# A change to a kernel

A Trainium2 kernel in Tile for eight cores. Each change is traced through the code before it is run; then its result is given, and at the end why.

## The inputs

From the reference program:

~~~python
kernel_name = 'mk_sandwich_d2_jaxref_r8_bdbc2e'
~~~

The reference program's inputs, by name, type and shape, before any split over the cores:

~~~text
L0_attn_hidden_states: bfloat16 [16, 256, 128]
L0_attn_Wq: bfloat16 [128, 128]
L0_attn_bq: bfloat16 [128]
L0_attn_Wk: bfloat16 [128, 128]
L0_attn_bk: bfloat16 [128]
L0_attn_Wv: bfloat16 [128, 128]
L0_attn_bv: bfloat16 [128]
L0_attn_Wo: bfloat16 [128, 128]
L0_attn_bo: bfloat16 [128]
L0_attn_ln_w: bfloat16 [128]
L0_attn_ln_b: bfloat16 [128]
L0_ffn_shared_w1: bfloat16 [512, 128]
L0_ffn_shared_w2: bfloat16 [128, 512]
L0_ffn_experts_w1: bfloat16 [8, 512, 128]
L0_ffn_experts_w2: bfloat16 [8, 128, 512]
L0_ffn_gate_w: bfloat16 [8, 128]
L1_attn_w_v: bfloat16 [128, 128]
L1_attn_b_v: bfloat16 [128]
L1_attn_w_wqk: bfloat16 [128, 256]
L1_attn_b_wqk: bfloat16 [256]
L1_attn_w_qk: bfloat16 [128, 256]
L1_attn_b_qk: bfloat16 [256]
L1_attn_w_out: bfloat16 [128, 128]
L1_attn_b_out: bfloat16 [128]
L1_attn_w_pos_embedding: bfloat16 [127]
L1_attn_pos_embedding: bfloat16 [511]
L1_ffn_Wr: bfloat16 [128, 16]
L1_ffn_Wg: bfloat16 [16, 128, 64]
L1_ffn_Wu: bfloat16 [16, 128, 64]
L1_ffn_Wd: bfloat16 [16, 64, 128]
L1_ffn_Sg: bfloat16 [128, 128]
L1_ffn_Su: bfloat16 [128, 128]
L1_ffn_Sd: bfloat16 [128, 128]
~~~

## The kernel

This version passes the check below.

~~~python
from itertools import zip_longest
import numpy as np
import concourse.bass as bass
import concourse.tile as tile
from concourse import mybir
F32 = mybir.dt.float32
BF = mybir.dt.bfloat16
ACT = mybir.ActivationFunctionType
OP = mybir.AluOpType
AX = mybir.AxisListType
PSUM = bass.MemoryType.PSUM
EPS = 1e-5
NB = 2
S = 256
D = 128
NH = 16
HD = 8
def input_shard_spec():
    eight = ("core_a", "core_b", "hbm")
    return {
        "L0_attn_hidden_states": (eight, None, None),
        "L0_ffn_experts_w1": (eight, None, None),
        "L0_ffn_experts_w2": (eight, None, None),
    }
def const_table():
    p = np.arange(128)
    bf = np.zeros((128, 384), np.float32)
    bf[p, p] = 1.0
    bf[0, 128:256] = 1.0
    bf[p, 256 + 127 - p] = 1.0
    words = (bf.view(np.uint32) >> 16).astype(np.uint16).view(np.float32)
    rest = np.zeros((128, 8), np.float32)
    rest[p, (p // HD) % 4] = 1.0
    rest[:, 4:6] = -0.5
    rest[:, 6] = EPS
    rest[:, 7] = EPS * EPS
    return np.concatenate([words, rest], axis=1)
class Net:
    def __init__(self, tc, ins, outs):
        self.tc, self.nc, self.outs = tc, tc.nc, outs
        self.starting, self.sides, self.rest, self.stT, self.loT = [], [], [None] * NB, [None] * NB, [None] * NB
        self.xT, self.G, self.CT, self.qk1 = [None] * NB, [None] * NB, [None] * NB, [None] * NB
        self.fill_from, self.xs, self.shift, self.fill = 3, [None] * NB, [None] * NB, []
        self.ins = {k: v[tuple(slice(None) for _ in v.shape)] for k, v in ins.items()}
    def load(self, cp):
        nc, ins = self.nc, self.ins
        t = lambda shape, dt, name: cp.tile(shape, dt, name=name)
        sync, act, gp = nc.sync, nc.scalar, nc.gpsimd
        self.x_bf = t([128, NB, 2, D], BF, "x_bf")
        xin = ins["L0_attn_hidden_states"]
        sync.dma_start(out=self.x_bf[:, 0], in_=xin[0].rearrange("(p i) d -> p i d", i=2))
        self.wqkv = t([128, 3, D], BF, "wqkv")
        self.cst = t([128, 200], F32, "cst")
        act.dma_start(out=self.cst[:], in_=nc.inline_tensor(const_table(), name="const_table")[:, :])
        self.lnwb = t([128, 2], BF, "lnwb")
        self.bqkv = t([128, 3 * D], BF, "bqkv")
        nc.vector.memset(self.bqkv[:], 0.0)
        sync.dma_start(out=self.lnwb[:, 0:1], in_=ins["L0_attn_ln_w"].unsqueeze(1))
        sync.dma_start(out=self.lnwb[:, 1:2], in_=ins["L0_attn_ln_b"].unsqueeze(1))
        for i, n in enumerate(("Wq", "Wk", "Wv")):
            sync.dma_start(out=self.wqkv[:, i], in_=ins["L0_attn_" + n][:, :])
        gp.dma_start(out=self.x_bf[:, 1], in_=xin[1].rearrange("(p i) d -> p i d", i=2))
        for i, n in enumerate(("bq", "bk", "bv")):
            sync.dma_start(out=self.bqkv[0:1, i * D:(i + 1) * D], in_=ins["L0_attn_" + n].unsqueeze(0))
        cb = self.cst[:].bitcast(BF)
        self.ident, self.row0, self.flip = cb[:, 0:128], cb[:, 128:256], cb[:, 256:384]
        self.maskf = self.cst[:, 192:196]
        self.nhalf = self.cst[:, 196:198]
        self.epsc = self.cst[:, 198:200]
        self.selm = t([128, 4, S], BF, "selm")
        gp.tensor_copy(self.selm[:], self.maskf.unsqueeze(2).broadcast_to([128, 4, S]))
        self.v1 = []
        for layer in range(2):
            row = []
            for b in range(NB):
                v = t([128, 2, NH, HD + 1], BF, f"v1_{layer}_{b}")
                gp.memset(v[:], 1.0)
                row.append(v)
            self.v1.append(row)
        self.vlh = [t([128, 2, NH, 2, HD + 1], BF, f"vlh{b}") for b in range(NB)]
        self.Cpad = [t([128, 2, 128], BF, f"Cpad{b}") for b in range(NB)]
        self.lnwbf = t([128, 2], F32, "lnwbf")
        nc.vector.tensor_copy(self.lnwbf[:], self.lnwb[:])
        self.bo = t([128, D], BF, "bo")
        sync.dma_start(out=self.bo[:], in_=ins["L0_attn_bo"].partition_broadcast(128))
        self.wo = t([128, D], BF, "wo")
        sync.dma_start(out=self.wo[:], in_=ins["L0_attn_Wo"][:, :])
        self.w1n = t([128, 2, 4, D], BF, "w1n")
        self.w2n = t([128, 2, 512], BF, "w2n")
        sync.dma_start(out=self.w1n[:, 0], in_=ins["L0_ffn_experts_w1"][0].rearrange("(p c) d -> p c d", c=4))
        sync.dma_start(out=self.w2n[:, 0], in_=ins["L0_ffn_experts_w2"][0])
        sync.dma_start(out=self.w1n[:, 1], in_=ins["L0_ffn_shared_w1"].rearrange("(p c) d -> p c d", c=4))
        sync.dma_start(out=self.w2n[:, 1], in_=ins["L0_ffn_shared_w2"][:, :])
        self.gw = t([128, D], BF, "gw")
        gp.memset(self.gw[:], 0.0)
        sync.dma_start(out=self.gw[0:8, :], in_=ins["L0_ffn_gate_w"][:, :])
        for b in range(NB):
            gp.memset(self.vlh[b][:], 0.0)
            gp.memset(self.Cpad[b][:], 0.0)
        self.selc = t([128, 8, 128], BF, "selc")
        gp.tensor_copy(self.selc[:].rearrange("p c (a f) -> p (c a) f", a=2), self.ident[:, 0:16].unsqueeze(2).broadcast_to([128, 16, 64]))
        self.wv1 = t([128, D], BF, "wv1")
        sync.dma_start(out=self.wv1[:], in_=ins["L1_attn_w_v"][:, :])
        self.wwqk = t([128, 2 * D], BF, "wwqk")
        sync.dma_start(out=self.wwqk[:], in_=ins["L1_attn_w_wqk"][:, :])
        self.wgqk = t([128, 2 * D], BF, "wgqk")
        sync.dma_start(out=self.wgqk[:], in_=ins["L1_attn_w_qk"][:, :])
        self.wout = t([128, D], BF, "wout")
        sync.dma_start(out=self.wout[:], in_=ins["L1_attn_w_out"][:, :])
        self.b1v = t([128, D], BF, "b1v")
        sync.dma_start(out=self.b1v[:], in_=ins["L1_attn_b_v"].partition_broadcast(128))
        self.b1o = t([128, D], BF, "b1o")
        sync.dma_start(out=self.b1o[:], in_=ins["L1_attn_b_out"].partition_broadcast(128))
        bq4 = t([128, 8], BF, "bq4")
        sync.dma_start(out=bq4[:, 0:2], in_=ins["L1_attn_b_wqk"].rearrange("(i p) -> p i", p=128))
        sync.dma_start(out=bq4[:, 2:4], in_=ins["L1_attn_b_qk"].rearrange("(i p) -> p i", p=128))
        sync.dma_start(out=bq4[:, 4:6], in_=ins["L1_attn_pos_embedding"][0:256].rearrange("(i p) -> p i", p=128))
        for h in range(2):
            sync.dma_start(out=bq4[h * 64:(h + 1) * 64, 6:7], in_=ins["L1_attn_w_pos_embedding"][0:64].unsqueeze(1))
        self.bq4r = bq4
        self.bq4 = t([128, 4], F32, "bq4f")
        self.posb = t([128, 3], F32, "posb")
        self.wr = t([128, 16], BF, "wr")
        sync.dma_start(out=self.wr[:], in_=ins["L1_ffn_Wr"][:, :])
        self.wg = t([128, 18, 64], BF, "wg")
        self.wu = t([128, 18, 64], BF, "wu")
        self.wd = t([128, 9, D], BF, "wd")
        for w, n, s in ((self.wg, "Wg", "Sg"), (self.wu, "Wu", "Su")):
            sync.dma_start(out=w[:, 16:18].rearrange("p a f -> p (a f)"), in_=ins["L1_ffn_" + s][:, :])
            sync.dma_start(out=w[:, 0:16], in_=ins["L1_ffn_" + n].rearrange("e d f -> d e f"))
        sync.dma_start(out=self.wd[:, 8], in_=ins["L1_ffn_Sd"][:, :])
        for h in range(2):
            sync.dma_start(out=self.wd[h * 64:(h + 1) * 64, 0:8],
                           in_=ins["L1_ffn_Wd"].rearrange("(c two) f d -> two f c d", two=2)[h])
        self.wt = [t([128, 2, 4, 128], BF, f"wt{e}") for e in range(2)]
        self.wall = t([128, 8, 2, 4, 128], BF, "wall")
        self.gwt = t([128, 8], BF, "gwt")
        self.rz = t([128, NB, 4, 32], F32, "rz")
        self.x1 = [t([128, 2, D], F32, f"xres{b}") for b in range(NB)]
    def prep_small(self):
        nc = self.nc
        ps = self.pp.tile([128, 128], BF, name="prep_ps", tag="ps1")
        nc.tensor.transpose(ps[:], self.gw[:], self.ident)
        nc.vector.tensor_copy(self.gwt[:], ps[:, 0:8])
        pf = self.pp.tile([128, 4], F32, name="flip_ps", tag="ps1")
        nc.tensor.matmul(pf[:, 0:3], self.flip, self.bq4r[:, 4:7], start=True, stop=True)
        nc.vector.tensor_copy(self.bq4[:], self.bq4r[:, 0:4])
        nc.vector.tensor_copy(self.posb[:, 0:1], pf[:, 1:2])
        nc.vector.tensor_copy(self.posb[:, 1:2], pf[:, 0:1])
        nc.vector.tensor_copy(self.posb[:, 2:3], pf[:, 2:3])
    def prep_w(self, e):
        nc = self.nc
        for half in range(2):
            ps = self.pp.tile([128, 4, 128], BF, name="prepw_ps", tag="ps1")
            for c in range(4):
                src = self.w2n[:, e].rearrange("p (q c) -> p c q", c=4)[:, c] if half else self.w1n[:, e, c]
                nc.tensor.transpose(ps[:, c], src, self.ident)
            nc.vector.tensor_copy(self.wt[e][:, half], ps[:])
    def prepare(self):
        yield 1.8
        self.prep_w(0)
        self.spread()
        yield 1.8
        self.prep_w(1)
        yield 1.8
        self.prep_small()
    def spread(self):
        with self.tc.collective(replica_groups=[list(range(8))], shared_outs=[self.wall[:]], sems=1) as cc:
            (recv,) = cc.sems
            flat = lambda a: a.rearrange("p a c q -> p (a c q)")
            cc.remote_dma_broadcast_einops(self.wall[:].rearrange("p r a c q -> p r (a c q)"), flat(self.wt[0][:]), remote_sem=recv, repeat="R p f -> S p R f")
            cc.wait_inc(recv, 16, acquire=[self.wall[:]])
    def weights(self, e, half):
        return self.wt[1][:, half] if e == 8 else self.wall[:, e, half]
    def stats(self, y, n, tag):
        nc, wp = self.nc, self.wp
        st = wp.tile([128, n, 6], F32, name="bnst", tag=tag + "st")
        mv = wp.tile([128, n, 2], F32, name="bnmv", tag=tag + "mv")
        for i in range(n):
            nc.vector.bn_stats(st[:, i], y[:, i])
        for i in range(n):
            nc.vector.bn_aggr(mv[:, i], st[:, i])
        return mv
    def rstd(self, mv, tag):
        nc, wp = self.nc, self.wp
        rs = wp.tile([128, 2], F32, name="rs", tag=tag + "rs")
        ve = wp.tile([128, 2], F32, name="ve", tag=tag + "ve")
        nc.vector.tensor_scalar(ve[:], mv[:, :, 1], EPS, None, OP.add)
        nc.gpsimd.tensor_tensor(rs[:], ve[:], self.nhalf, OP.pow)
        return rs
    def add_ln(self, b, y, x_in):
        nc, wp = self.nc, self.wp
        mv = self.stats(y, 2, "a")
        rs = self.rstd(mv, "a")
        for i in range(2):
            nc.vector.scalar_tensor_tensor(self.x1[b][:, i], y[:, i], rs[:, i:i + 1], x_in[:, i], OP.mult, OP.add)
        if self.shift[b] is None:
            self.shift[b] = wp.tile([128, 2], F32, name=f"shift{b}", bufs=1)
            nc.gpsimd.tensor_tensor(self.shift[b][:], mv[:, :, 0], rs[:], OP.mult)
        else:
            sh = wp.tile([128, 2], F32, name="sh", tag="sh")
            nc.gpsimd.tensor_tensor(sh[:], mv[:, :, 0], rs[:], OP.mult)
            nc.gpsimd.tensor_tensor(self.shift[b][:], self.shift[b][:], sh[:], OP.add)
    def ln(self, b):
        nc, wp = self.nc, self.wp
        mv = self.stats(self.x1[b], 2, "b")
        return mv, self.rstd(mv, "b")
    def attend(self, b, qT, kz, v1, bias=None, before=None, lag=3):
        nc = self.nc
        av = None
        todo = []
        state = {"first": True}
        def weigh(n):
            for kt, gp, jp, ex in todo[:n]:
                for gg in range(2):
                    for jj in range(2):
                        h = 4 * (2 * gp + gg) + 2 * jp + jj
                        for qt in range(2):
                            nc.tensor.matmul(av[:, qt, h], ex[:, gg, jj, qt * 128:(qt + 1) * 128], v1[:, kt, h],
                                             start=state["first"], stop=True, skip_group_check=True)
                            state["first"] = False
            del todo[:n]
        for c in range(8):
            kt, gp, jp = c // 4, c % 2, (c // 2) % 2
            sim = self.bp.tile([128, 2, 2, S], F32, name="sim", tag="big")
            for jj in range(2):
                for gg in range(2):
                    g, j = 2 * gp + gg, 2 * jp + jj
                    r = slice(32 * g, 32 * g + 32)
                    nc.tensor.matmul(sim[:, gg, jj], kz[r, j, kt * 128:(kt + 1) * 128], qT[r, :], start=True, stop=True)
            ex = self.wp.tile([128, 2, 2, S], BF, name="ex", tag="ex", bufs=6)
            nc.scalar.activation(ex[:], sim[:], ACT.Exp, bias=0.0 if bias is None else bias[:, kt:kt + 1])
            todo.append((kt, gp, jp, ex))
            if before is not None and c in before:
                before[c]()
            if c % 2 and c >= lag:
                if av is None:
                    av = self.pp.tile([128, 2, NH, HD + 1], F32, name="av", tag=f"ps{b}")
                weigh(2)
            yield 0.904
        self.rest[b] = lambda: (weigh(len(todo)), av)[1]
    def tick(self, dt):
        for side in self.sides:
            side[0] -= dt
        while self.sides:
            side = min(self.sides, key=lambda s: s[0])
            if side[0] > 0:
                break
            self.advance(side)
    def advance(self, side):
        with self.tc.high_priority(offset=400):
            dt = next(side[1], None)
        if dt is None:
            self.sides.remove(side)
        else:
            side[0] += dt
    def launch(self, gen):
        self.starting.append([0, gen])
    def run(self, main):
        for dt in main:
            self.tick(dt)
        for side in self.starting:
            self.sides.append(side)
            self.advance(side)
        self.starting = []
    def until(self, ready):
        while not ready():
            self.tick(max(0, min(s[0] for s in self.sides)))
    def normalise(self, av, rz, out):
        nc = self.nc
        nc.vector.reciprocal(rz, av[:, :, :, HD])
        nc.vector.tensor_tensor(out, av[:, :, :, 0:HD], rz.unsqueeze(3).broadcast_to([128, 2, NH, HD]), OP.mult)
    def transpose2(self, b, src, dst):
        nc = self.nc
        ps = self.pp.tile([128, 2, 128], BF, name="tp", tag=f"ps{b}")
        for i in range(2):
            nc.tensor.transpose(ps[:, i], src[:, i], self.ident)
        nc.vector.tensor_copy(dst, ps[:].rearrange("p i q -> p (i q)"))
    def start(self):
        nc, wp = self.nc, self.wp
        T = 4
        x = self.x_bf[:].rearrange("p b i d -> p (b i) d")
        st = wp.tile([128, T, 6], F32, name="st0", bufs=1)
        mv = wp.tile([128, T, 2], F32, name="mv0", bufs=1)
        rs = wp.tile([128, 2, T], F32, name="rs0", bufs=1)
        sd = wp.tile([128, 2, T], F32, name="sd0", bufs=1)
        dummy = wp.tile([128, 2], F32, name="dummy", bufs=1)
        nc.vector.memset(dummy[:], 0.0)
        nc.scalar.activation(dummy[:, 0:1], dummy[:, 1:2], ACT.Sqrt)
        self.L = wp.tile([128, T, D], F32, name="L", bufs=1)
        xi = wp.tile([128, T, D], BF, name="xi", bufs=1)
        self.qT0, self.kz0 = [None] * NB, [None] * NB
        def one(b):
            bs = slice(2 * b, 2 * b + 2)
            for i in (2 * b, 2 * b + 1):
                nc.vector.bn_stats(st[:, i], x[:, i])
                nc.vector.bn_aggr(mv[:, i], st[:, i])
            nc.scalar.activation(sd[:, 1, bs], mv[:, bs, 1], ACT.Sqrt, bias=self.epsc[:, 1:2], scale=1.0 + EPS)
            nc.scalar.activation(sd[:, 0, bs], mv[:, bs, 1], ACT.Sqrt, bias=self.epsc[:, 0:1])
            nc.vector.reciprocal(rs[:, 1, bs], sd[:, 1, bs])
            for i in (2 * b, 2 * b + 1):
                nc.vector.tensor_scalar(xi[:, i], x[:, i], mv[:, i, 0:1], rs[:, 1, i:i + 1], OP.subtract, OP.mult)
            yield
            xps = self.pp.tile([128, 2, 128], BF, name="xps", tag=f"ps{b}")
            for i in range(2):
                nc.tensor.transpose(xps[:, i], xi[:, 2 * b + i], self.ident)
            xT = wp.tile([128, S], BF, name="xT0")
            nc.vector.tensor_scalar(xT[:], xps[:].rearrange("p i q -> p (i q)"), self.lnwbf[:, 0:1], self.lnwbf[:, 1:2], OP.mult, OP.add)
            yield
            ss = wp.tile([128, 2, 32], F32, name="ss0")
            qk = wp.tile([128, 2, 2 * D], BF, name="qk0")
            qkv = self.bp.tile([128, 2, 512], F32, name="qkvps", tag="big")
            pss = [qkv[:, i, 0:3 * D] for i in range(2)]
            for i in range(2):
                nc.tensor.matmul(pss[i], self.row0, self.bqkv[:], start=True, stop=False)
            for i in range(2):
                nc.tensor.matmul(pss[i], xT[:, i * 128:(i + 1) * 128], self.wqkv[:].rearrange("p a d -> p (a d)"), start=False, stop=True)
            for i in range(2):
                sq = wp.tile([128, 2 * D], F32, name="sq0")
                nc.scalar.activation(sq[:], pss[i][:, 0:2 * D], ACT.Square)
                nc.vector.reduce_sum(ss[:, i], sq[:].rearrange("p (h d) -> p h d", d=HD), axis=AX.X)
            nrm = wp.tile([128, 2, 32], F32, name="nrm0")
            rn = wp.tile([128, 2, 32], F32, name="rn0")
            nc.scalar.activation(nrm[:], ss[:], ACT.Sqrt)
            nc.vector.reciprocal(rn[:], nrm[:])
            for i in range(2):
                nc.vector.scalar_tensor_tensor(qk[:, i].rearrange("p (h d) -> p h d", d=HD), rn[:, i].unsqueeze(2).broadcast_to([128, 32, HD]), 1e12,
                                               pss[i][:, 0:2 * D].rearrange("p (h d) -> p h d", d=HD), OP.min, OP.mult)
            for i in range(2):
                nc.scalar.copy(self.v1[0][b][:, i, :, 0:HD], pss[i][:, 2 * D:].rearrange("p (h d) -> p h d", d=HD))
            yield
            tps = self.pp.tile([128, 2, 2, 128], BF, name="qkT", tag=f"ps{b}")
            for a in range(2):
                for i in range(2):
                    nc.tensor.transpose(tps[:, a, i], qk[:, i, a * D:(a + 1) * D], self.ident)
            qT = wp.tile([128, S], BF, name=f"qT0_{b}", bufs=1)
            kz = wp.tile([128, 4, S], BF, name=f"kz0_{b}", bufs=1)
            nc.scalar.copy(qT[:], tps[:, 0].rearrange("p i q -> p (i q)"))
            kT = tps[:, 1].rearrange("p i q -> p (i q)")
            nc.vector.tensor_tensor(kz[:], kT.unsqueeze(1).broadcast_to([128, 4, S]), self.selm[:], OP.mult)
            self.qT0[b], self.kz0[b] = qT, kz
        for _ in zip_longest(*(one(b) for b in range(NB))):
            pass
        gp = nc.gpsimd
        nm = wp.tile([128, T], F32, name="nm0", bufs=1)
        self.Lh = wp.tile([128, T, D], BF, name="Lh", bufs=1)
        self.Ll = wp.tile([128, T, D], BF, name="Ll", bufs=1)
        nc.vector.reciprocal(rs[:, 0], sd[:, 0])
        gp.tensor_scalar(nm[:], mv[:, :, 0], -1.0, None, OP.mult)
        for i in range(T):
            gp.tensor_scalar(self.L[:, i], x[:, i], nm[:, i:i + 1], rs[:, 0, i:i + 1], OP.add, OP.mult)
            gp.tensor_tensor(self.L[:, i], self.L[:, i], self.bo[:], OP.add)
            gp.tensor_copy(self.Lh[:, i], self.L[:, i])
            gp.tensor_tensor(self.Ll[:, i], self.L[:, i], self.Lh[:, i], OP.subtract)
    def settle(self, b, stage, name):
        wp = self.wp
        yield 1.8
        av = self.rest[b]()
        st = wp.tile([128, 2, NH, HD], BF, name=f"state{name}", tag="state")
        self.normalise(av, self.rz[:, b, stage].rearrange("p (q h) -> p q h", q=2), st[:])
        yield 1.9
        sT = wp.tile([128, S], BF, name=f"stateT{name}", tag="stateT")
        self.transpose2(b, st[:].rearrange("p q h d -> p q (h d)"), sT[:])
        self.stT[b] = sT
        yield 0.7
    def l0_step(self, b, step):
        yield from self.attend(b, self.qT0[b], self.kz0[b], self.v1[0][b])
        self.launch(self.l0_after1(b) if step == 0 else self.l0_after2(b))
    def l0_after1(self, b):
        self.qT0[b] = None
        yield from self.settle(b, 0, "1")
        self.qT0[b] = self.stT[b]
    def l0_after2(self, b):
        nc = self.nc
        yield from self.settle(b, 1, "2")
        sT = self.stT[b]
        ops = self.pp.tile([128, 2, D], F32, name="ops", tag=f"ps{b}")
        for i in range(2):
            nc.tensor.matmul(ops[:, i], self.ident, self.Lh[:, 2 * b + i], start=True, stop=False)
            nc.tensor.matmul(ops[:, i], self.ident, self.Ll[:, 2 * b + i], start=False, stop=False)
            nc.tensor.matmul(ops[:, i], sT[:, i * 128:(i + 1) * 128], self.wo[:], start=False, stop=True)
        self.add_ln(b, ops, self.x_bf[:, b])
        yield from self.normed_T(b, True)
        self.l0_gate(b)
    def normed_T(self, b, split):
        nc, wp = self.nc, self.wp
        mv, rs = self.ln(b)
        hi = wp.tile([128, 2, D], BF, name="xhi", tag="xhi")
        xT = wp.tile([128, S], BF, name="xTn", tag="xTn")
        for i in range(2):
            nc.vector.tensor_scalar(hi[:, i], self.x1[b][:, i], mv[:, i, 0:1], rs[:, i:i + 1], OP.subtract, OP.mult)
        if split:
            nm = wp.tile([128, 2], F32, name="nmx", tag="nmx")
            xn = wp.tile([128, 2, D], F32, name="xn", tag="xn")
            nc.gpsimd.tensor_scalar(nm[:], mv[:, :, 0], -1.0, None, OP.mult)
            for i in range(2):
                nc.gpsimd.tensor_scalar(xn[:, i], self.x1[b][:, i], nm[:, i:i + 1], rs[:, i:i + 1], OP.add, OP.mult)
        yield 5.0 if split else 6.0
        ps = self.pp.tile([128, 2, 128], BF, name="xnps", tag=f"ps{b}")
        for i in range(2):
            nc.tensor.transpose(ps[:, i], hi[:, i], self.ident)
        if not split:
            nc.vector.tensor_copy(xT[:].rearrange("p (q i) -> p i q", i=2), ps[:])
            self.xT[b] = xT
            yield 0.7
            return
        nc.vector.tensor_copy(xT[:], ps[:].rearrange("p i q -> p (i q)"))
        self.xT[b] = xT
        lo = wp.tile([128, 2, D], BF, name="xlo", tag="xlo")
        loT = wp.tile([128, S], BF, name="xloT", tag="xloT")
        nc.vector.tensor_tensor(lo[:], xn[:], hi[:], OP.subtract)
        yield 0.9
        self.transpose2(b, lo, loT[:])
        self.loT[b] = loT
        yield 0.7
    def gate_logits(self, b, w, n):
        nc = self.nc
        ps = self.pp.tile([128, 2, n], F32, name="glps", tag=f"ps{b}")
        for i in range(2):
            for a, x in enumerate((self.xT[b], self.loT[b])):
                nc.tensor.matmul(ps[:, i], x[:, i * 128:(i + 1) * 128], w[:], start=(a == 0), stop=(a == 1))
        return ps
    def l0_gate(self, b):
        nc, wp = self.nc, self.wp
        lg = self.gate_logits(b, self.gwt, 8)
        m8 = wp.tile([128, 2, 8], F32, name="m8", tag="m8")
        mid = wp.tile([128, 2], F32, name="mid", tag="mid")
        th = wp.tile([128, 2, 8], F32, name="th8", tag="th8")
        G = wp.tile([128, 2, 8], F32, name="G", tag="G")
        for i in range(2):
            nc.vector.max(m8[:, i], lg[:, i])
        nc.vector.tensor_tensor(mid[:], m8[:, :, 0], m8[:, :, 1], OP.add)
        nc.vector.tensor_scalar(mid[:], mid[:], -0.5, None, OP.mult)
        for i in range(2):
            nc.scalar.activation(th[:, i], lg[:, i], ACT.Tanh, bias=mid[:, i:i + 1])
        nc.vector.tensor_scalar(th[:], th[:], 0.5, 0.5, OP.mult, OP.add)
        for i in range(2):
            nc.vector.scalar_tensor_tensor(G[:, i], lg[:, i], m8[:, i, 1:2], th[:, i], OP.is_ge, OP.mult)
        self.G[b] = G
    def l0_ffn(self, b):
        nc, wp = self.nc, self.wp
        xT = self.xT[b]
        acc = wp.tile([128, 2, D], F32, name="facc", tag="facc")
        todo = []
        def down(e, hs, yp):
            for i in range(2):
                for c in range(4):
                    nc.tensor.matmul(yp[:, i], hs[:, c, i * 128:(i + 1) * 128], self.weights(e, 1)[:, c], start=(c == 0), stop=(c == 3))
            if e == 8:
                nc.vector.tensor_copy(acc[:], yp[:])
            else:
                for i in range(2):
                    nc.vector.scalar_tensor_tensor(acc[:, i], yp[:, i], self.G[b][:, i, e:e + 1], acc[:, i], OP.mult, OP.add)
        for n, e in enumerate((8, 0, 1, 2, 3, 4, 5, 6, 7, None, None)):
            if e is not None:
                hp = self.fp.tile([128, 4, S], F32, name="hp", tag="hp")
                for c in range(4):
                    nc.tensor.matmul(hp[:, c], self.weights(e, 0)[:, c], xT[:], start=True, stop=True)
                hs = wp.tile([128, 4, S], BF, name="hs", tag="hs", bufs=4)
                nc.scalar.activation(hs[:], hp[:], ACT.Silu)
                todo.append((e, hs))
            if n > 1:
                yp = self.fp.tile([128, 2, D], F32, name="yp", tag="yp")
                if todo[0][0] != 8:
                    self.until(lambda: self.G[b] is not None)
                down(*todo.pop(0), yp)
            yield 1.07
        self.xT[b] = None
        self.launch(self.l1_pre(b, acc))
    def l1_pre(self, b, acc):
        nc, wp = self.nc, self.wp
        self.add_ln(b, acc, self.x1[b][:])
        yield from self.normed_T(b, False)
        xT = self.xT[b]
        v1, vlh = self.v1[1][b], self.vlh[b]
        qT, kz = [None, None], [None, None]
        for a, w in ((1, self.wwqk), (0, self.wgqk)):
            bi = 2 if a == 0 else 0
            pq = self.pp.tile([128, 2, S], F32, name="pq", tag=f"ps{b}")
            for c in (1, 0):
                nc.tensor.matmul(pq[:, c], w[:, c * D:(c + 1) * D], xT[:], start=True, stop=True)
            kb = wp.tile([128, S], BF, name="kb", tag=f"kb{a}")
            nc.vector.tensor_scalar(kb[:], pq[:, 1], self.bq4[:, bi + 1:bi + 2], None, OP.add)
            q = wp.tile([128, S], BF, name="q1", tag=f"q1{a}")
            nc.vector.tensor_scalar(q[:], pq[:, 0], self.bq4[:, bi:bi + 1], None, OP.add)
            k = wp.tile([128, 4, S], BF, name="k1", tag=f"k1{a}")
            nc.vector.tensor_tensor(k[:], kb[:].unsqueeze(1).broadcast_to([128, 4, S]), self.selm[:], OP.mult)
            qT[a], kz[a] = q, k
            if a == 1:
                yield 1.2
            if a == 1:
                vp = self.pp.tile([128, 2, D], F32, name="v1ps", tag=f"ps{b}")
                for i in range(2):
                    nc.tensor.matmul(vp[:, i], xT[:, i * 128:(i + 1) * 128], self.wv1[:], start=True, stop=True)
                for i in range(2):
                    nc.vector.tensor_tensor(v1[:, i, :, 0:HD], vp[:, i].rearrange("p (h d) -> p h d", d=HD),
                                            self.b1v[:].rearrange("p (h d) -> p h d", d=HD), OP.add)
                for hf in range(2):
                    hs = slice(hf * 64, (hf + 1) * 64)
                    nc.gpsimd.tensor_copy(vlh[hs, :, :, hf], v1[hs])
                yield 0.9
        self.qk1[b] = (qT, kz)
    def l1_attn(self, b):
        nc, wp = self.nc, self.wp
        qT, kz = self.qk1[b]
        v1, vlh = self.v1[1][b], self.vlh[b]
        exs = []
        for gp in range(2):
            sim = self.bp.tile([128, 2, 2, 4, 64], F32, name="wsim", tag="big")
            for i in range(2):
                for j in range(4):
                    for gg in range(2):
                        for hf in range(2):
                            r = slice(32 * (2 * gp + gg), 32 * (2 * gp + gg) + 32)
                            w0 = i * 128 + hf * 64
                            nc.tensor.matmul(sim[hf * 64:(hf + 1) * 64, gg, i, j], kz[1][r, j, w0:w0 + 64], qT[1][r, w0:w0 + 64],
                                             start=True, stop=True)
            ex = wp.tile([128, 2, 2, 4, 64], BF, name="wex", tag="wex")
            nc.scalar.activation(ex[:], sim[:], ACT.Exp, bias=self.posb[:, 2:3], scale=HD ** -0.5)
            exs.append(ex)
            yield 1.0
        wT = wp.tile([128, S], BF, name="wT", tag="wT")
        wst = wp.tile([128, 2, NH, HD], BF, name="wst", tag="wst")
        def weigh():
            wav = self.pp.tile([128, NH, 2, HD + 1], F32, name="wav", tag=f"ps{b}")
            for gp in range(2):
                for i in range(2):
                    for gg in range(2):
                        for j in range(4):
                            h = 4 * (2 * gp + gg) + j
                            nc.tensor.matmul(wav[64 * i:64 * i + 64, h], exs[gp][:, gg, i, j], vlh[:, i, h].rearrange("p a d -> p (a d)"),
                                             start=(gp + gg + j == 0), stop=True, skip_group_check=True)
            rzw = self.rz[:, b, 3].rearrange("p (f h) -> p h f", f=2)
            nc.vector.reciprocal(rzw, wav[:, :, :, HD])
            nc.vector.tensor_tensor(wst[:].rearrange("p f h d -> p h f d"), wav[:, :, :, 0:HD], rzw.unsqueeze(3).broadcast_to([128, NH, 2, HD]), OP.mult)
        def turn():
            wps = self.pp.tile([128, 2, 128], BF, name="wtp", tag=f"ps{b}")
            for f in range(2):
                nc.tensor.transpose(wps[:, f], wst[:, f].rearrange("p h d -> p (h d)"), self.ident)
            nc.vector.tensor_copy(wT[:].rearrange("p (i f q) -> p f i q", i=2, f=2), wps[:].rearrange("p f (i q) -> p f i q", i=2))
        yield from self.attend(b, qT[0], kz[0], v1, bias=self.posb, before={1: weigh, 4: turn}, lag=5)
        self.xT[b] = None
        self.launch(self.l1_after(b, wT))
    def l1_after(self, b, wT):
        nc, wp = self.nc, self.wp
        yield from self.settle(b, 2, "3")
        sT = self.stT[b]
        ops = self.pp.tile([128, 2, D], F32, name="ops1", tag=f"ps{b}")
        for i in range(2):
            nc.tensor.matmul(ops[:, i], self.row0, self.b1o[:], start=True, stop=False)
            for a, z in enumerate((wT, sT)):
                nc.tensor.matmul(ops[:, i], z[:].rearrange("p (q i) -> p i q", i=2)[:, i], self.wout[:], start=False, stop=(a == 1))
        self.add_ln(b, ops, self.x1[b][:])
        yield from self.normed_T(b, True)
        yield from self.l1_gate(b)
    def l1_gate(self, b):
        nc, wp = self.nc, self.wp
        lg = self.gate_logits(b, self.wr, 16)
        m8 = wp.tile([128, 2, 8], F32, name="m8b", tag="m8")
        nm = wp.tile([128, 2], F32, name="nm", tag="nm")
        th = wp.tile([128, 2, 16], F32, name="th16", tag="th16")
        zs = wp.tile([128, 2], F32, name="zs", tag="zs")
        mk = wp.tile([128, 2, 16], F32, name="mk", tag="mk")
        C = self.Cpad[b]
        for i in range(2):
            nc.vector.max(m8[:, i], lg[:, i])
        nc.vector.tensor_scalar(nm[:], m8[:, :, 0], -0.5, None, OP.mult)
        for i in range(2):
            nc.scalar.activation(th[:, i], lg[:, i], ACT.Tanh, bias=nm[:, i:i + 1], scale=0.5)
        for i in range(2):
            nc.vector.tensor_scalar(mk[:, i], lg[:, i], m8[:, i, 1:2], None, OP.is_ge)
        nc.vector.tensor_scalar(th[:], th[:], -0.5, 0.5, OP.mult, OP.add)
        nc.vector.reciprocal(th[:], th[:])
        nc.vector.tensor_scalar(th[:], th[:], -1.0, None, OP.add)
        nc.vector.reduce_sum(zs[:], th[:], axis=AX.X)
        nc.vector.tensor_tensor(mk[:], mk[:], th[:], OP.mult)
        nc.vector.reciprocal(zs[:], zs[:])
        nc.vector.tensor_tensor(C[:, :, 0:16], mk[:], zs[:].unsqueeze(2).broadcast_to([128, 2, 16]), OP.mult)
        yield 3.0
        CT = wp.tile([128, S], BF, name="CT", tag="CT")
        self.transpose2(b, C, CT[:])
        self.CT[b] = CT
    def l1_ffn(self, b, mine):
        nc, wp = self.nc, self.wp
        xT = self.xT[b]
        p = wp.tile([128, 9, S], BF, name="p1", tag="p1")
        h = wp.tile([128, 8, S], BF, name="h1", tag="h1")
        for (c0, c1) in ((8, 9), (0, 2), (2, 4), (4, 6), (6, 8)):
            n = c1 - c0
            gu = self.bp.tile([128, 2, 2, S], F32, name="gu", tag="big")
            for a, w in enumerate((self.wg, self.wu)):
                for c in range(c0, c1):
                    nc.tensor.matmul(gu[:, a, c - c0], w[:, 2 * c:2 * c + 2].rearrange("p a f -> p (a f)"), xT[:], start=True, stop=True)
            sg = wp.tile([128, 2, S], BF, name="sg", tag="sg", bufs=3)
            nc.scalar.activation(sg[:, 0:n], gu[:, 0, 0:n], ACT.Silu)
            nc.vector.tensor_tensor(p[:, c0:c1], gu[:, 1, 0:n], sg[:, 0:n], OP.mult)
            yield 0.6
        self.until(lambda: self.CT[b] is not None)
        CT = self.CT[b]
        cb = [self.bp.tile([128, 4, S], F32, name="cb", tag="big") for _ in range(2)]
        cs = wp.tile([128, 4, S], BF, name="cs", tag="cs")
        yp = self.bp.tile([128, 2, 512], F32, name="yp1", tag="big")
        def down(c, src):
            for i in range(2):
                nc.tensor.matmul(yp[:, i, 0:D], src[:, i * 128:(i + 1) * 128], self.wd[:, c], start=(c == 8), stop=(c == 7))
        for q, c in ((0, 0), (1, 0), (0, 2), (1, 2)):
            for d in range(c, c + 2):
                nc.tensor.matmul(cb[q][:, d], self.selc[:, 4 * q + d], CT[:], start=True, stop=True)
            if q:
                nc.scalar.copy(cs[:, c:c + 2], cb[q][:, c:c + 2])
        down(8, p[:, 8])
        for q, c in ((0, 0), (0, 2), (1, 0), (1, 2)):
            nc.vector.tensor_tensor(h[:, 4 * q + c:4 * q + c + 2], (cs if q else cb[0])[:, c:c + 2], p[:, 4 * q + c:4 * q + c + 2], OP.mult)
        for c in range(8):
            down(c, h[:, c])
        yp = yp[:, :, 0:D]
        mv = self.stats(yp, 2, "a")
        rs = self.rstd(mv, "a")
        yield 0.5
        t = wp.tile([128, 2, D], F32, name="lnt2", tag="lnt")
        sh = wp.tile([128, 2], F32, name="sh2", tag="sh")
        nc.gpsimd.tensor_tensor(sh[:], mv[:, :, 0], rs[:], OP.mult)
        nc.gpsimd.tensor_tensor(sh[:], self.shift[b][:], sh[:], OP.add)
        for i in range(2):
            nc.vector.scalar_tensor_tensor(t[:, i], yp[:, i], rs[:, i:i + 1], self.x1[b][:, i], OP.mult, OP.add)
        for i in range(2):
            nc.vector.tensor_scalar(mine[:, i], t[:, i], sh[:, i:i + 1], None, OP.subtract)
def kernel(tc, ins, outs):
    nc = tc.nc
    out = outs[0]
    net = Net(tc, ins, outs)
    with tc.sbuf_pool(name="const", bufs=1) as cp:
        net.load(cp)
        mine = cp.tile([128, NB, 2, D], BF, name="mine")
        every = [cp.tile([128, 8, 2 * D], BF, name=f"every{b}") for b in range(NB)]
        with tc.sbuf_pool(name="work", bufs=2) as wp, tc.psum_pool(name="ps", bufs=1) as pp:
            net.wp, net.pp = wp, pp
            order = tc.manual_schedule(engines={mybir.EngineType.PE})
            with tc.psum_pool(name="big", bufs=3) as bp:
                net.bp = bp
                order.__enter__()
                net.start()
                net.sides.append([0, net.prepare()])
                for step in range(2):
                    for b in range(NB):
                        net.until(lambda: net.qT0[b] is not None)
                        net.run(net.l0_step(b, step))
            with tc.psum_pool(name="ffn", bufs=2, reuse_waits="tile") as fp:
                net.fp = fp
                for b in range(NB):
                    net.until(lambda: net.xT[b] is not None)
                    net.run(net.l0_ffn(b))
            with tc.psum_pool(name="big1", bufs=3, reuse_waits="tile") as bp:
                net.bp = bp
                for b in range(NB):
                    net.until(lambda: net.qk1[b] is not None)
                    net.run(net.l1_attn(b))
                for b in range(NB):
                    net.until(lambda: net.xT[b] is not None)
                    net.run(net.l1_ffn(b, mine[:, b]))
                    with tc.collective(replica_groups=[list(range(8))], shared_outs=[every[b][:]], sems=1) as cc:
                        (recv,) = cc.sems
                        cc.remote_dma_broadcast_einops(every[b][:], mine[:, b].rearrange("p i d -> p (i d)"), remote_sem=recv, repeat="R p f -> S p R f")
                        cc.wait_inc(recv, 16, acquire=[every[b][:]])
                    nc.sync.dma_start(out=out[:, :, :].rearrange("(r b) (p i) d -> b p r (i d)", b=NB, i=2)[b], in_=every[b][:])
                order.__exit__(None, None, None)
~~~

## The check

Each version is built for the chip and then run in the instruction-level simulator with its race detector on. The run must end, and the outputs must be finite and agree with the reference within bounds. A version can fail by a data race, a semaphore race, a deadlock, NaN or inf, wrong values, a read of memory that it has not written, or a refusal by the build. The simulator fills memory that was never written with NaN and refuses most reads of bytes that still belong to an earlier tile. Tile gives a tile its slot at its first write; tiles of one tag take their slots in the order in which the code first writes them, while other ready work may be reordered; a deadlock over slots is found when the kernel is built. The race detector takes semaphore waits and drains, with what follows from them, as order. Queue order serves between TensorE's matmuls and transposes, except in the row-tile case below; on another engine it does not order a compute instruction's write after an earlier compute instruction's read, whatever the distance. It also counts as data races, when nothing orders them, two engines on one PSUM bank and 32-partition quadrant, reads included; two matmuls from different row tiles of one tiling mode into one bank and quadrant; and two Pool instructions in which different Q7 cores both read or both write the same 16 partitions, the cores being counted from each operand's start partition. A wait on an engine's compute instruction covers its earlier compute instructions. Most reads of SBUF or PSUM bytes last written under another tensor's name are refused, padding included.

## Change 1, to the kernel above

~~~diff
--- before.py
+++ after.py
@@ -40,7 +40,7 @@
         self.tc, self.nc, self.outs = tc, tc.nc, outs
         self.starting, self.sides, self.rest, self.stT, self.loT = [], [], [None] * NB, [None] * NB, [None] * NB
         self.xT, self.G, self.CT, self.qk1 = [None] * NB, [None] * NB, [None] * NB, [None] * NB
-        self.fill_from, self.xs, self.shift, self.fill = 3, [None] * NB, [None] * NB, []
+        self.weighed, self.shift = 0, [None] * NB
         self.ins = {k: v[tuple(slice(None) for _ in v.shape)] for k, v in ins.items()}
     def load(self, cp):
         nc, ins = self.nc, self.ins
@@ -135,6 +135,8 @@
         self.wt = [t([128, 2, 4, 128], BF, f"wt{e}") for e in range(2)]
         self.wall = t([128, 8, 2, 4, 128], BF, "wall")
         self.gwt = t([128, 8], BF, "gwt")
+        self.ones = t([128, 128], BF, "ones")
+        gp.memset(self.ones[:], 1.0)
         self.rz = t([128, NB, 4, 32], F32, "rz")
         self.x1 = [t([128, 2, D], F32, f"xres{b}") for b in range(NB)]
     def prep_small(self):
@@ -289,7 +291,7 @@
         nc.scalar.activation(dummy[:, 0:1], dummy[:, 1:2], ACT.Sqrt)
         self.L = wp.tile([128, T, D], F32, name="L", bufs=1)
         xi = wp.tile([128, T, D], BF, name="xi", bufs=1)
-        self.qT0, self.kz0 = [None] * NB, [None] * NB
+        self.qT0, self.kz0, self.q0 = [None] * NB, [None] * NB, [None] * NB
         def one(b):
             bs = slice(2 * b, 2 * b + 2)
             for i in (2 * b, 2 * b + 1):
@@ -339,6 +341,7 @@
             kT = tps[:, 1].rearrange("p i q -> p (i q)")
             nc.vector.tensor_tensor(kz[:], kT.unsqueeze(1).broadcast_to([128, 4, S]), self.selm[:], OP.mult)
             self.qT0[b], self.kz0[b] = qT, kz
+            self.q0[b] = qT
         for _ in zip_longest(*(one(b) for b in range(NB))):
             pass
         gp = nc.gpsimd
@@ -544,6 +547,7 @@
     def l1_after(self, b, wT):
         nc, wp = self.nc, self.wp
         yield from self.settle(b, 2, "3")
+        self.weighed += 1
         sT = self.stT[b]
         ops = self.pp.tile([128, 2, D], F32, name="ops1", tag=f"ps{b}")
         for i in range(2):
@@ -553,6 +557,112 @@
         self.add_ln(b, ops, self.x1[b][:])
         yield from self.normed_T(b, True)
         yield from self.l1_gate(b)
+    def check_sums(self, flag):
+        gp, wp = self.nc.gpsimd, self.wp
+        rz = self.rz[:].rearrange("p b s n -> p (b s n)")
+        n = NB * 4 * 32
+        lo = wp.tile([128, n], F32, name="in_lo", bufs=1)
+        hi = wp.tile([128, n], F32, name="in_hi", bufs=1)
+        gp.tensor_scalar(lo[:], rz, 1e-26, None, OP.is_gt)
+        gp.tensor_scalar(hi[:], rz, 1e26, None, OP.is_lt)
+        gp.tensor_tensor(lo[:], lo[:], hi[:], OP.mult)
+        while n > 1:
+            n //= 2
+            gp.tensor_tensor(lo[:, 0:n], lo[:, 0:n], lo[:, n:2 * n], OP.mult)
+        gp.tensor_copy(flag, lo[:, 0:1].broadcast_to([128, 2]))
+    def count(self, flags):
+        nc, wp = self.nc, self.wp
+        ps = self.pp.tile([128, 8], F32, name="good_ps", tag="ps0")
+        nc.tensor.matmul(ps[0:1, :], self.ones[:, 0:1], flags, start=True, stop=True)
+        least = wp.tile([1, 1], mybir.dt.int32, name="least", bufs=1)
+        nc.vector.tensor_reduce(least[:], ps[0:1, :], axis=AX.X, op=OP.min)
+        return least
+    def key_rows(self):
+        nc, wp = self.nc, self.wp
+        ps = self.sp.tile([128, 4, S], F32, name="rows_ps", tag="sim")
+        dg = wp.tile([128, 3, 128], BF, name="dg", bufs=1)
+        for a in range(3):
+            nc.vector.tensor_scalar(dg[:, a], self.ident, self.posb[:, a:a + 1], None, OP.mult)
+            nc.tensor.matmul(ps[:, a, 0:128], self.ones[:], dg[:, a], start=True, stop=True)
+        self.grow = wp.tile([128, 1, S], F32, name="grow", bufs=1)
+        self.wrow = wp.tile([128, 2, S], F32, name="wrow", bufs=1)
+        for a in range(2):
+            nc.vector.tensor_copy(self.grow[:, 0, a * 128:(a + 1) * 128], ps[:, a, 0:128])
+        nc.vector.memset(self.wrow[:], -1e30)
+        for qt in range(2):
+            for hf in range(2):
+                w = 2 * qt + hf
+                nc.vector.tensor_copy(self.wrow[64 * hf:64 * hf + 64, qt, 64 * w:64 * w + 64], ps[64 * hf:64 * hf + 64, 2, 0:64])
+    def attend_max(self, b, qT, kz, v1, bias=None, scale=1.0):
+        nc, wp = self.nc, self.wp
+        av = self.pp.tile([128, 2, NH, HD + 1], F32, name="avm", tag=f"ps{b}")
+        for qt in range(2):
+            for g in range(4):
+                r = slice(32 * g, 32 * g + 32)
+                sim = self.sp.tile([128, 4, S], F32, name="simm", tag="sim")
+                for j in range(4):
+                    nc.tensor.matmul(sim[:, j], qT[r, qt * 128:(qt + 1) * 128], kz[r, j, :], start=True, stop=True)
+                z = wp.tile([128, 4, S], F32, name="zm", tag="zm")
+                if bias is None:
+                    nc.vector.tensor_copy(z[:], sim[:])
+                else:
+                    row = bias[:, min(qt, bias.shape[1] - 1)]
+                    nc.vector.scalar_tensor_tensor(z[:], sim[:], scale, row.unsqueeze(1).broadcast_to([128, 4, S]), OP.mult, OP.add)
+                nm = wp.tile([128, 4], F32, name="nmm", tag="nmm")
+                nc.vector.reduce_max(nm[:], z[:], axis=AX.X)
+                nc.vector.tensor_scalar(nm[:], nm[:], -1.0, None, OP.mult)
+                ex = wp.tile([128, 4, S], BF, name="exm", tag="exm")
+                for j in range(4):
+                    nc.scalar.activation(ex[:, j], z[:, j], ACT.Exp, bias=nm[:, j:j + 1])
+                pt = self.sp.tile([128, 4, 2, 128], BF, name="exps", tag="ext")
+                for j in range(4):
+                    for kt in range(2):
+                        nc.tensor.transpose(pt[:, j, kt], ex[:, j, kt * 128:(kt + 1) * 128], self.ident)
+                exT = wp.tile([128, 4, 2, 128], BF, name="exTm", tag="exTm")
+                nc.vector.tensor_copy(exT[:], pt[:])
+                for j in range(4):
+                    for kt in range(2):
+                        nc.tensor.matmul(av[:, qt, 4 * g + j], exT[:, j, kt], v1[:, kt, 4 * g + j], start=(kt == 0), stop=(kt == 1),
+                                         skip_group_check=True)
+        return av
+    def window_max(self, b):
+        wp = self.wp
+        qT, kz = self.qk1[b]
+        av = self.attend_max(b, qT[1], kz[1], self.v1[1][b], self.wrow, HD ** -0.5)
+        wst = wp.tile([128, 2, NH, HD], BF, name="wstm", tag="wstm")
+        self.normalise(av, self.rz[:, b, 3].rearrange("p (q h) -> p q h", q=2), wst[:])
+        wT = wp.tile([128, S], BF, name="wTm", tag="wTm")
+        self.transpose2(b, wst[:].rearrange("p q h d -> p q (h d)"), wT[:])
+        return wT
+    def again(self, mine):
+        tc = self.tc
+        self.xT, self.G, self.CT, self.qk1 = [None] * NB, [None] * NB, [None] * NB, [None] * NB
+        self.shift = [None] * NB
+        drain = lambda: self.until(lambda: not self.sides)
+        with tc.psum_pool(name="safe0", bufs=2) as self.sp:
+            self.key_rows()
+            for b in range(NB):
+                for after, qT in ((self.l0_after1, self.q0[b]), (self.l0_after2, None)):
+                    av = self.attend_max(b, qT or self.stT[b], self.kz0[b], self.v1[0][b])
+                    self.rest[b] = lambda av=av: av
+                    for _ in after(b):
+                        pass
+        with tc.psum_pool(name="safef", bufs=2) as self.fp:
+            for b in range(NB):
+                self.run(self.l0_ffn(b))
+            drain()
+        with tc.psum_pool(name="safe1", bufs=2) as self.sp:
+            for b in range(NB):
+                wT = self.window_max(b)
+                qT, kz = self.qk1[b]
+                av = self.attend_max(b, qT[0], kz[0], self.v1[1][b], self.grow)
+                self.rest[b] = lambda av=av: av
+                for _ in self.l1_after(b, wT):
+                    pass
+        with tc.psum_pool(name="safeg", bufs=3) as self.bp:
+            for b in range(NB):
+                self.run(self.l1_ffn(b, mine[b]))
+            drain()
     def l1_gate(self, b):
         nc, wp = self.nc, self.wp
         lg = self.gate_logits(b, self.wr, 16)
@@ -631,8 +741,16 @@
     net = Net(tc, ins, outs)
     with tc.sbuf_pool(name="const", bufs=1) as cp:
         net.load(cp)
-        mine = cp.tile([128, NB, 2, D], BF, name="mine")
-        every = [cp.tile([128, 8, 2 * D], BF, name=f"every{b}") for b in range(NB)]
+        width = [2 * D + 2, 2 * D]
+        packed = [cp.tile([128, width[b]], BF, name=f"mine{b}") for b in range(NB)]
+        mine = [packed[b][:, 0:2 * D].rearrange("p (i d) -> p i d", i=2) for b in range(NB)]
+        every = [cp.tile([128, 8, width[b]], BF, name=f"every{b}") for b in range(NB)]
+        def send(b):
+            with tc.collective(replica_groups=[list(range(8))], shared_outs=[every[b][:]], sems=1) as cc:
+                (recv,) = cc.sems
+                cc.remote_dma_broadcast_einops(every[b][:], packed[b][:], remote_sem=recv, repeat="R p f -> S p R f")
+                cc.wait_inc(recv, 16, acquire=[every[b][:]])
+            nc.sync.dma_start(out=out[:, :, :].rearrange("(r b) (p i) d -> b p r (i d)", b=NB, i=2)[b], in_=every[b][:, :, 0:2 * D])
         with tc.sbuf_pool(name="work", bufs=2) as wp, tc.psum_pool(name="ps", bufs=1) as pp:
             net.wp, net.pp = wp, pp
             order = tc.manual_schedule(engines={mybir.EngineType.PE})
@@ -657,10 +775,16 @@
                     net.run(net.l1_attn(b))
                 for b in range(NB):
                     net.until(lambda: net.xT[b] is not None)
-                    net.run(net.l1_ffn(b, mine[:, b]))
-                    with tc.collective(replica_groups=[list(range(8))], shared_outs=[every[b][:]], sems=1) as cc:
-                        (recv,) = cc.sems
-                        cc.remote_dma_broadcast_einops(every[b][:], mine[:, b].rearrange("p i d -> p (i d)"), remote_sem=recv, repeat="R p f -> S p R f")
-                        cc.wait_inc(recv, 16, acquire=[every[b][:]])
-                    nc.sync.dma_start(out=out[:, :, :].rearrange("(r b) (p i) d -> b p r (i d)", b=NB, i=2)[b], in_=every[b][:])
+                    net.run(net.l1_ffn(b, mine[b]))
+                    if b == 0:
+                        net.until(lambda: net.weighed == NB)
+                        net.check_sums(packed[0][:, 2 * D:2 * D + 2])
+                    nc.vector.memset(mine[b], 0.0)
+                    send(b)
+                least = net.count(every[0][:, :, 2 * D])
                 order.__exit__(None, None, None)
+            worst = nc.values_load(least[0:1, 0:1], min_val=0, max_val=128)
+            with tc.If(worst < 1000):
+                net.again(mine)
+                for b in range(NB):
+                    send(b)
~~~

### Trace

1. Hunks in order.
 - `__init__`: drops the fill fields, adds `self.weighed`.
 - `load`: adds const tile `ones`, memset by gp.
 - `start`: keeps `self.q0[b] = qT`.
 - `l1_after`: counts `weighed` after `settle`.
 - New methods: `check_sums` (reads `rz`; SBUF `in_lo`/`in_hi`), `count` (PSUM tag `ps0`), `key_rows` and `attend_max` (PSUM tags `sim`, `ext`, `ps{b}`), `window_max`, `again`.
 - `kernel`: `packed` becomes per-b tiles, and `packed`/`every` are 258 columns wide for b=0; `send(b)` wraps the collective and output DMA. The first-pass loop gains `check_sums` and a memset of `mine[b]`; `count` follows it. Then come `values_load`, `tc.If(worst < 1000)` and a second pass with second sends.

2. Control. `nc.vector.memset(mine[b], 0.0)` follows `l1_ffn`, so the first sends carry zeros. Is zero the final output? `least` is a minimum of counts of at most 128, so `worst < 1000` holds on every core and `again` runs everywhere. The second `send` overwrites `out`. The result therefore rests wholly on `again`, and no core can skip a collective that another enters.

3. Flag path. `rz` is [128,2,4,32], so n=256. Stages 0, 1 and 2 are written by `settle`, stage 3 by `weigh`, for each b. Could stage 2 of b=1 be unwritten at the read? `net.until(lambda: net.weighed == NB)` forces both `settle`s to be traced first. The tree halves 256→128→...→1; each step reads columns 0:n and n:2n, both written. The flag fills columns 256:258, so `packed[0]` has no unwritten column at `send(0)`.

4. `count`. lhsT is `ones[:, 0:1]`, [128,1]; rhs is `every[0][:, :, 256]`, [128,8]; output is row 0, 8 columns. The reduction reads exactly those and gives 128 as int32; it is a minimum, not an accumulation. `l1_ffn(1)` waits until `CT[1]` exists, the last act of `l1_after(1)`, so no side still owes work on `ps0`/`ps1`. PE waits for the first receive here and no peer needs later PE work to send. This closes.

5. PSUM space in `again`. `pp` holds two one-bank tags. `safe0` and `safe1`: `sim` is 4·256·4 = 4096 B, two banks, ×2 = 4; `ext` is 4·2·128·2 = 2048 B, one bank, ×2 = 2. Total 8 banks. `safef`: `hp` 4 + `yp` 2 + 2 = 8. `safeg`: 3×2 + 2 = 8. It fits exactly. SBUF growth is about 24 KiB on a layout led by `wall` (16 KiB) and `ex` (12 KiB), far from the limit.

6. `key_rows`. With a diagonal `dg[:, a]`, ones.T @ dg gives out[q,k] = posb[k,a]. `posb` holds bf16 values moved by `flip`, so the bf16 `dg` is exact. `grow` takes a=0 and a=1 for keys 0–127 and 128–255, matching `bias[:, kt:kt + 1]`. `wrow` is -1e30 except for w = 2·qt+hf: rows 64hf.., keys 64w..64w+63, values posb[0:64,2]. `bq4` repeats the 64 values in both halves, so flipped halves agree. Every PSUM byte read was written.

7. `attend_max`, first trip (qt=0, g=0): four matmuls with K=32 on row tile 0 write `sim[:, j]`, j=0,1 in one bank and j=2,3 in the next. `kz[r, j]` keeps partitions of head 4g+j, the same head as `v1[:, kt, 4 * g + j]`. g=1 takes the other slot. g=2 (row tile 64) reuses slot 0: can it meet g=0's matmuls unordered? The slot is released by the DVE read into `zm`, which followed g=0's matmuls by semaphore. Closed. Last trip (qt=1, g=3) uses row tile 96 in the same way.

8. Values. z = sim·scale + row, max over 256 keys, exp(z − max); masked keys give exp of about -1e30, zero, not NaN. The sum is at least about 1, so `reciprocal` stays finite. `pt` is 8 transposes of 256 B, all aligned pairs, filling one bank, all read.

9. Accumulation in `av`. Sixteen heads × two qt share one bank. The PSUM page of the Trainium skill says a `first_mm` clears the bits of the whole bank and quadrants; does head j+1's start spoil head j? Order is j: kt=0 start, kt=1 add, then the next j. Finished groups only lose bits, not data. PE is no longer under `manual_schedule`; could kt=0 of j=1 go before kt=1 of j=0? Both operands of kt=1 (`exT`, written whole by one copy, and `v1`) become ready with kt=0's, and in any case matmuls into one bank of one tile keep code order in TensorE's queue. No operand arrives late.

10. The same question where operands arrive at different times. `gate_logits` puts i=0 and i=1 in one bank, with `xT` ready before `loT`. If i=1's start ran before i=0's `loT` matmul, the latter would overwrite. But `glps` uses tag `ps{b}` with bufs=1, and its previous tile is `tp`, whose reader is the copy into `loT`. The slot opens only after `loT` exists, so all four are ready together. `ops` and `ops1` close likewise, as `sT` comes from the preceding `tp`. `l0_ffn`'s `yp` groups take whole `hs`.

11. Old tiles. `q0[b]` and `kz0[b]` are bufs=1 under private names, never replaced. `Lh`, `Ll`, `v1[0]`, `wall` are unchanged. `shift{b}` is allocated again with bufs=1; the old tile's last reader is the first-pass `l1_ffn`, before the block, so the slot is free. Tags with two buffers: `xTn` goes b0, b1, then `l1_pre` b0 after `l0_ffn(0)` has read the first; `q1*`, `k1*`, `G`, `facc`, `CT` have at most two live tiles each. No cycle.

12. State in `again`. `l0_after1` uses `q0[b]`, the next uses `stT[b]`. `l0_after2` sets `xT` and `G`, so no `until` spins on empty sides. After `drain()` both `l1_pre`s are finished, and `qk1` is set. `window_max` uses `qT[1]`, `kz[1]` and scale HD^-0.5, with transposed position qt·128+q, the layout `turn` built as i·128+f·64+q. `l1_after` sets `CT` before `l1_ffn`, and the `yp` of `l1_ffn` has one bank per i.

13. Second sends. `every[b]` is rewritten by peers after a local out DMA and, for b=0, the `count` matmul read it; `packed[b]` is rewritten after a remote read. These go through the same `tc.collective` with `shared_outs`, whose ready signals peers wait for; Tile orders the local accesses. `count` also precedes the branch. Whether the builder accepts a collective inside a conditional block, and folds `worst < 1000`, is not visible here. The Trainium skill does not say. `out` is written twice with a tracked write-after-write.

14. Weighing. No definite fault was found. The riskiest access is the second remote write into `every[b]` inside the branch, closed by `shared_outs=[every[b][:]]` with `cc.wait_inc(recv, 16, ...)`. Next is `av`'s bank-wide start flag, closed by code order in TensorE's queue. The forecast is that the forced second pass reproduces the reference and the version passes, with residual risk in the branch machinery.

Verdict before the run: it passes the check (chance of passing: 66 in 100).

### Result

The version passed the check.

## Why change 1 passed

A near version read memory that it had not written, or went out of bounds:

~~~text
concourse.bass_interp.WorkerFailure: Worker process crashed during simulation: 1 (exit code 1), 2 (exit code 1), 7 (exit code 1)
Worker 1 raised RuntimeError: Attempt to read data for sbuf tensor mine0_190 (id: 48) accessed memory that's partially uninitialized
(The other workers' errors are in this exception's `raised`, and on stderr.)
~~~

From that version to this one:

~~~diff
--- before.py
+++ after.py
@@ -570,5 +570,5 @@
             n //= 2
             gp.tensor_tensor(lo[:, 0:n], lo[:, 0:n], lo[:, n:2 * n], OP.mult)
-        gp.tensor_copy(flag, lo[:, 0:1])
+        gp.tensor_copy(flag, lo[:, 0:1].broadcast_to([128, 2]))
     def count(self, flags):
         nc, wp = self.nc, self.wp
@@ -779,5 +779,5 @@
                     if b == 0:
                         net.until(lambda: net.weighed == NB)
-                        net.check_sums(packed[0][:, 2 * D:2 * D + 1])
+                        net.check_sums(packed[0][:, 2 * D:2 * D + 2])
                     nc.vector.memset(mine[b], 0.0)
                     send(b)
~~~

The easiest place to break is the extra width of core-to-core buffer 0. `width = [2 * D + 2, 2 * D]` makes `packed[0]` 258 columns, and `send` reads all of it through `packed[b][:]`. `nc.vector.memset(mine[b], 0.0)` and `l1_ffn` write columns 0 to 255. The only writer of columns 256 and 257 is `gp.tensor_copy(flag, lo[:, 0:1].broadcast_to([128, 2]))`, called with `packed[0][:, 2 * D:2 * D + 2]`.

In the near version the flag is one column, `2 * D:2 * D + 1`, so column 257 has no writer. The message says that a read of `mine0_190` met "partially uninitialized" memory. It names no instruction, but nothing except `send` reads `packed[0]`, so the first `send(0)` is the reader. The deciding rule is the check's: most reads of memory that was never written are refused, this send's among them. Nothing uses column 257 later: `count` reads column `2 * D`, and the output DMA reads `0:2 * D`.

The branch runs on all cores, since each count is at most 128 and the test is `worst < 1000`, so `again` replaces the zeros sent first. The sends inside the arm announce their own counts. A reader of `every[b]` there, the output DMA, waits for that arm's count because `acquire` names the buffer.

On a chip. No chip run of this version is shown, and a pass in the simulator leaves that open.

The trace in hindsight. The forecast was right. Step 3 decided it: the flag "fills columns 256:258", so the send finds no unwritten column. That is the near version's fault exactly. Step 2 also mattered, showing that the zeroed first result is always replaced.

No step that the verdict rests on proves false, but two wordings are wrong. Step 13 speaks of "a remote read" of `packed[b]`: a broadcast with `repeat=` is a push, so this core's own send reads `packed[b]`. Step 14 lists `cc.wait_inc` with `shared_outs`: that call declares a count, which holds this core's later accesses to `every[b]` and not directly the peers' writes; those are held by the ready signals that step 13 names.

Step 13 left open whether a collective may stand inside the conditional block and whether the test behaves as written; the pass settles both for the build and the simulator. Step 9 leaned on code order for PE after `manual_schedule` ends, which matmuls into one bank of one tile keep in TensorE's queue.

To carry over. When a buffer sent whole is widened to carry a flag, count the columns the send reads against those the flag's writer covers, padding included.
